# A change to a kernel

A Trainium2 kernel in raw Bass. Each change is traced through the code before it is run; then its result is given, and at the end why.

## The inputs

From the reference program:

~~~python
kernel_name = 'mk_decoder_postln_d2_seqx_r4_7ba172'
~~~

The reference program's inputs, by name, type and shape:

~~~text
x: float32 [8, 256, 256]
ctx_1024: float32 [8, 256, 256]
mask_BxS2_if1: int32 [8, 256]
L0_attn_wq: float32 [256, 256]
L0_attn_wk: float32 [256, 256]
L0_attn_wv: float32 [256, 256]
L0_attn_wg: float32 [256, 256]
L0_attn_wo: float32 [256, 256]
L0_attn_ln_w: float32 [256]
L0_attn_ln_b: float32 [256]
L0_xattn_Wq: float32 [256, 256]
L0_xattn_Wk: float32 [256, 256]
L0_xattn_Wv: float32 [256, 256]
L0_xattn_Wo: float32 [256, 256]
L0_ffn_norm_w: float32 [256]
L0_ffn_router_w: float32 [256, 8]
L0_ffn_w1: float32 [8, 256, 512]
L0_ffn_w3: float32 [8, 256, 512]
L0_ffn_w2: float32 [8, 512, 256]
L1_attn_WQ: float32 [256, 256]
L1_attn_WK: float32 [256, 256]
L1_attn_WV: float32 [256, 256]
L1_attn_WO: float32 [256, 256]
L1_xattn_Wq: float32 [256, 256]
L1_xattn_bq: float32 [256]
L1_xattn_Wk: float32 [256, 256]
L1_xattn_bk: float32 [256]
L1_xattn_Wv: float32 [256, 256]
L1_xattn_bv: float32 [256]
L1_xattn_Wp: float32 [256, 256]
L1_xattn_bp: float32 [256]
L1_ffn_gate_w: float32 [8, 256]
L1_ffn_gate_b: float32 [8]
L1_ffn_w1: float32 [8, 256, 256]
L1_ffn_b1: float32 [8, 256]
L1_ffn_w3: float32 [8, 256, 256]
L1_ffn_b3: float32 [8, 256]
L1_ffn_w2: float32 [8, 256, 256]
L1_ffn_b2: float32 [8, 256]
L1_ffn_ws1: float32 [512, 256]
L1_ffn_bs1: float32 [512]
L1_ffn_ws3: float32 [512, 256]
L1_ffn_bs3: float32 [512]
L1_ffn_ws2: float32 [256, 512]
L1_ffn_bs2: float32 [256]
~~~

## The kernel

This version passes the check below. Parts that the changes do not touch are left out, as marked.

~~~python
from contextlib import ExitStack
import numpy as np
import concourse.bass as bass
from concourse import mybir
F32 = mybir.dt.float32
BF16 = mybir.dt.bfloat16
F16 = mybir.dt.float16
I32 = mybir.dt.int32
ALU = mybir.AluOpType
ACT = mybir.ActivationFunctionType
AX = mybir.AxisListType
P = 128
NB = 8
S = 256
D = 256
H = 16
HD = D // H
KC = D // P
TPB = S // P
NT = NB * TPB
# ... lines 21 to 75 left out
    def __init__(self, eng, sem, base=0, per=0, i=0):
        self.eng, self.sem, self.base, self.per, self.i, self.n = eng, sem, base, per, i, 0
# ... lines 78 to 134 left out
        self.eng, self.sem, self.n = eng, sem, base
# ... lines 136 to 140 left out
STRIPS = 4
ROWS = P // STRIPS
PASSES = 3
def rows_of(r):
    return slice(ROWS * r, ROWS * (r + 1))
# ... lines 146 to 416 left out
def attention_block_0(nc, g, dram):
# ... lines 418 to 425 left out
    with nc.Block(no_gpsimd_drain=True) as block:
        @block.sync
        def _(sp):
            for b in range(NB):
                sp.dma_start(X[:, TPB * b:TPB * (b + 1), :], dram["x"][b].rearrange("(t p) d -> p t d", p=P)).then_inc(g.x_loaded[b], 16)
            for b in range(NB):
                if b >= CTX:
                    R.wait_full(sp, ("xV", b - CTX))
                sp.dma_start(g.CT[b % CTX][:], dram["ctxT"][b]).then_inc(g.context_loaded[b % CTX], 16)
            for c in range(KC):
                R.wait_full(sp, ("sO", NB - 2, c))
            for e in AHEAD:
                sp.dma_start(g.EXPERTS[:, e * 2 * EXPERT // 3:(e + 1) * 2 * EXPERT // 3], dram["wa_0"][e]).then_inc(g.w_loaded, 16)
        @block.gpsimd
        def _(pool):
            pool.dma_start(g.MASKK[:], dram["maskT"]).then_inc(g.mask_loaded, 16)
# ... lines 442 to 445 left out
            pool.dma_start(g.MASKI[:], dram["mask"].partition_broadcast(P)).then_inc(g.mask_loaded, 16)
# ... lines 447 to 499 left out
        def _(act):
            for name, t in (("wq5", g.WF), ("ident", g.IDENT), ("identb", g.IDENTB), ("deck", g.DECK), ("decq", g.DECQ), ("pair", g.PAIR), ("hiddenb", g.HIDB),
                            ("two", g.TWO), ("lnwb", g.LNWB)):
                act.dma_start(t[:], dram[name].partition_broadcast(P) if name == "lnwb" else dram[name]).then_inc(g.loaded[name], 16)
                if name == "wq5":
                    for n in "kv":
                        act.dma_start(g.W[n][:], dram["a0" + n]).then_inc(g.context_w_loaded, 16)
            for n in "qo":
                act.dma_start(g.W[n][:], dram["a0" + n]).then_inc(g.attn_w_loaded, 16)
# ... lines 509 to 588 left out
        def _(dve):
# ... lines 590 to 640 left out
            def quantised_input(b):
                level(dve, chain, g.XN[:], g.INV[:], g.XS[:])
# ... lines 643 to 910 left out
                    project_features(("K", b0), KREF)
                if b2 is not None:
                    project_tokens(("rP", b2), ("rZ", b2), OREF, g.ZQT)
                if b1 is not None:
                    retention_values(b1, 0)
                if b3 is not None:
                    shifts(pe, g, b3)
                if b4 is not None:
                    softmax_values(pe, g, b4, 0)
                if b1 is not None:
                    retention_values(b1, 1)
                if b3 is not None:
                    weight_scores(pe, g, b3, 2)
    g.attended = NB
    g.stats["out"].used = NB
    g.rp_base = g.xb_base = g.km_base = 0
    g.ctx_base = 0
def settle(eng, g):
    eng.sem_inc(g.settled, 1)
E = 8
TILES = 2 * NT + E - 1
XSLOTS = 4
PEELED = 3
SCATTER_LAG = 6
BT = 4
BLOCKS = NT // BT
AHEAD_BLOCKS = 3
QUARTERS = 4
QT = NT // QUARTERS
def moe_layer(nc, g, dram, out, layer):
    with ExitStack() as scope:
        def ab(name, shape, dt=F32):
            return scope.enter_context(nc.sbuf_tensor(f"{name}_{layer}", shape, dt))
        FH = (512, 256)[layer]
        g.FH, g.FC = FH, FH // P
        if layer == 0:
            room = Room(g.EXPERTS)
# ... lines 948 to 954 stand in the diff
            g.GATE = [ab(f"GATE{n}", [P, NT]) for n in range(2)]
        token_statistics(g, ab)
        g.IDX, g.SIDX, g.EXP = ab("IDX", [P, TILES], I32), ab("SIDX", [P, TILES], I32), ab("EXP", [P, TILES], I32)
        if layer == 0:
            g.X0, g.NORMW, g.SQ = ab("X0", [P, NT, D]), ab("NORMW", [P, KC]), ab("SQ", [P, NT])
        else:
            g.BCOL = ab("BCOL", [P, E, 2 * FH // P])
        for turn in range(2 - layer):
            with ExitStack() as buffers:
                route_buffers(nc, g, buffers, layer, turn)
                route_tokens(nc, g, dram, layer, turn)
            with ExitStack() as buffers:
                tile_buffers(nc, g, buffers, layer)
                expert_tiles(nc, g, dram, out, layer, turn)
            g.moe += 1
def token_statistics(g, ab):
    g.TST, g.TMV, g.TVE, g.TRSTD = ab("TST", [P, NT, 6]), ab("TMV", [P, NT, 2]), ab("TVE", [P, NT]), ab("TRSTD", [P, NT])
def route_buffers(nc, g, scope, layer, turn):
    def ab(name, shape, dt=F32):
        return scope.enter_context(nc.sbuf_tensor(f"{name}_{g.moe}", shape, dt))
    g.ZNT = g.ZNT_1 if layer else g.NORMED_T
    if turn:
        room = ab("ROOM", [P, 4 * QT * D])
        g.SQUARES = room[:].rearrange("p (t d) -> p t d", t=NT)
        g.places = quarter_places(room[:]) + quarter_places(g.NORMED.rearrange("p t d -> p (t d)"))
    g.TMAX, g.LOGIT, g.SCORE = ab("TMAX", [P, NT]), ab("LOGIT", [P, NT, E]), ab("SCORE", [P, NT, E])
    g.RANK, g.LEFT, g.TOP = ab("RANK", [P, NT, E]), ab("LEFT", [P, NT, E]), ab("TOP", [P, NT])
    g.CHOSEN, g.BOTH = ab("CHOSEN", [P, 2, NT, E]), ab("BOTH", [P, NT, E], BF16)
    g.PAIRS, g.SUMS = ab("PAIRS", [P, 2, NT, E]), ab("SUMS", [P, 2, NT])
    g.TOTAL, g.TILE, g.UPTO, g.CUM, g.BASE = ab("TOTAL", [P, E]), ab("TILE", [P, E]), ab("UPTO", [P, E, E]), ab("CUM", [P, E]), ab("BASE", [P, E])
    g.PLACE, g.PF, g.PJ = ab("PLACE", [P, NT, E]), ab("PF", [P, 2, NT]), ab("PJ", [P, 2, NT])
    g.PJH, g.PSH = ab("PJH", [P, 2, NT], F16), ab("PSH", [P, 2, NT], F16)
    g.ROW1, g.ROWS1, g.NONE = ab("ROW1", [P, TILES]), ab("ROWS1", [P, TILES]), ab("NONE", [P, TILES])
    g.OJ = ab("OJ", [P, 2, TILES, NT], F16)
    g.OS = room[:, 0:P * NT].bitcast(F16).rearrange("p (n s t) -> p n s t", n=2, t=NT) if turn else ab("OS", [P, 2, P, NT], F16)
    g.LE, g.ENDED = ab("LE", [P, TILES, E]), ab("ENDED", [P, TILES])
    g.LGT = ab("LGT", [P, BT * P])
    if layer == 0:
        g.ZN = g.NORMED
# ... lines 994 to 1000 stand in the diff
        g.CWS, g.CWT = ab("CWS", [P, NT, 3, ROWS], BF16), ab("CWT", [3 * ROWS, NT * P], BF16)
def quarter_places(room):
    room = room.rearrange("p (k n t d) -> p k n t d", k=2, n=2, t=QT)
    return [room[:, k, :, :, :] for k in range(2)]
def tile_buffers(nc, g, scope, layer):
    def ab(name, shape, dt=F32):
        return scope.enter_context(nc.sbuf_tensor(f"{name}_{g.moe}", shape, dt))
    g.YS = ab("YS", [P, XSLOTS, D])
    g.ROWS_T, g.SLT, g.HH = ab("ROWS_T", [P, 2, KC, P]), ab("SLT", [P, 2, g.FC, P]), ab("HH", [P, 2, g.FC, P])
    place = ab("PLACE_G", [P, 4 * QT * D])
    g.BT, g.WCUR = ab("BT", [P, 2, 2 * g.FC]), place[:, 0:2 * KC * 2 * g.FH].rearrange("p (k c n) -> p k c n", k=2, c=KC)
    if layer == 1:
        g.places = quarter_places(place[:]) + quarter_places(ab("PLACE_H", [P, 4 * QT * D])[:])
ROUTE_CONST = E * E + E + P + 2 * TILES + NT
def route_constants():
    rows = [np.tril(np.ones((E, E))).reshape(-1), E - np.arange(E), np.arange(P), np.arange(TILES), NT * P + 1 + np.arange(TILES) % 2]
    same = np.tile(np.concatenate(rows), (P, 1))
    token = np.arange(NT)[None, :] * P + np.arange(P)[:, None] + 1
    return np.concatenate([same, token], axis=1).astype(np.float32)
PLACE_STEPS = 8, 3
def route_tokens(nc, g, dram, layer, turn):
    R, X = g.ring, g.X
    k = g.moe + 1
    first_load = layer == 1 or turn == 0
    gathered = layer == 0 and turn == 1
    FC = 4
    left = range(AHEAD_BLOCKS if layer == 1 else 0, BLOCKS)
    names = [("lg",)] if layer == 1 else []
    for b in left:
        names += [("zT", b, c) for c in range(KC)]
        if b == 1 and layer == 0:
            names += [("lg",)]
    names += [("lt",)]
    if layer == 1:
        for n in range(BLOCKS):
            for f in range(FC):
                names += [("h1", n, f), ("h3", n, f)]
# ... lines 1038 to 1058 left out
    def logits(pe, blocks):
        for c in range(KC):
            for b in blocks:
# ... lines 1062 to 1066 left out
                last = pe.matmul(R.bank(("lg",))[rows_of(b), :], g.RWN[:, c, :], g.ZNT[:, c, BT * P * b:BT * P * (b + 1)], start=(c == 0), stop=(c == KC - 1))
# ... lines 1068 to 1109 left out
    def pieces_of_bias(dve, step):
        dve.wait_ge(g.pieces_loaded, 16)
        step(dve.memset(g.CWS[:], 0.0))
        for j in range(3):
            own = slice(ROWS * j, ROWS * (j + 1))
# ... lines 1115 to 1193 left out
    def shared_vector(dve, step, places):
# ... lines 1195 to 1200 left out
        for n in range(BLOCKS):
            for f in range(FC):
# ... lines 1203 to 1206 left out
                for _ in range(PLACE_STEPS[0] if n == 0 and f == FC - 1 else PLACE_STEPS[1] if n else 0):
                    next(places, None)
            if n == BLOCKS - 1:
                for _ in places:
# ... lines 1211 to 1225 left out
    def shared_tensor(pe):
        def output(n):
            R.wait_all_drained(pe, [("h3", n, f) for f in range(FC)])
            for p in range(BT // 2):
                R.wait_free(pe, ("o", n, p))
                for t in range(2):
                    for f in range(FC):
                        pe.matmul(R.bank(("o", n, p))[:, D * t:D * (t + 1)], g.HT[n % 2][:, f, (2 * p + t) * P:(2 * p + t + 1) * P],
                                  g.W2[:, D * f:D * (f + 1)], start=(f == 0), stop=False)
                    at = (BT * n + 2 * p + t) * P
                    last = pe.matmul(R.bank(("o", n, p))[:, D * t:D * (t + 1)], g.CWT[:, at:at + P], g.B2S[:], start=False, stop=True)
                R.filled(last, ("o", n, p))
        pe.wait_ge(g.shared_loaded, 48)
        pe.wait_ge(g.bias_loaded, 32)
        for n in range(BLOCKS):
            for f in range(FC):
                for which, wt in (("h1", g.W1), ("h3", g.W3)):
                    R.wait_free(pe, (which, n, f))
                    for c in range(KC):
                        at = (c * FC + f) * P
                        last = pe.matmul(R.bank((which, n, f)), wt[:, at:at + P], g.ZNT[:, c, BT * P * n:BT * P * (n + 1)], start=(c == 0), stop=(c == KC - 1))
                    R.filled(last, (which, n, f))
            if n == 0:
                count(pe)
                pe.wait_ge(g.gates_ready, 1)
                for b in range(BLOCKS):
                    R.wait_free(pe, ("gT", b))
                    for t in range(BT):
                        last = pe.matmul(R.bank(("gT", b))[0:3 * ROWS, P * t:P * (t + 1)], g.CWS[:, BT * b + t, :, :].rearrange("p j k -> p (j k)"), g.IDENTB[:], start=True, stop=True)
                    R.filled(last, ("gT", b))
            if n == 1:
                R.wait_all_drained(pe, [("gT", b) for b in range(BLOCKS)])
            if n == BLOCKS - 1:
                lists(pe)
            if n:
                output(n - 1)
        output(BLOCKS - 1)
    with nc.Block(no_gpsimd_drain=True) as block:
# ... lines 1264 to 1270 stand in the diff
                sp.dma_start(g.TRIB[:], dram["earlier"]).then_inc(g.router_loaded, 16)
                if layer == 0:
                    sp.dma_start(g.NORMW[:], dram["normw"]).then_inc(g.router_loaded, 16)
# ... lines 1274 to 1281 stand in the diff
                    sp.dma_start(g.WA[:, e, :, :].rearrange("p c n -> p (c n)"), dram[f"wa_{layer}"][e]).then_inc(g.w_loaded, 16)
                sp.dma_start(g.WB[:, e, :, :].rearrange("p c n -> p (c n)"), dram[f"wb_{layer}"][e]).then_inc(g.w_loaded, 16)
            if layer == 1:
                for b in range(BLOCKS):
                    store_rows(sp, X, b)
            if first_load:
                for e in range(E):
                    load(e)
            if turn:
                token_loads(sp, g, 0)
            sp.wait_ge(g.rows_stored, k * BLOCKS * 16)
        @block.gpsimd
        def _(pool):
            if layer == 0:
                for b in range(BLOCKS):
                    tiles = slice(BT * b, BT * (b + 1))
# ... lines 1298 to 1304 stand in the diff
            pool.wait_ge(g.idx_ready, k)
            pool.wait_ge(g.rows_stored, k * BLOCKS * 16)
            for j in range(XSLOTS):
                gather_rows(pool, g, j)
        @block.scalar
        def _(act):
            for b in left:
                if turn:
                    act.wait_ge(g.g_used, b + 1)
                if layer == 0:
                    for t in range(BT * b, BT * (b + 1)):
                        last = act.activation(g.SQUARES[:, t, :], X[:, t, :], ACT.Square, scale=D ** -0.5, accum_out=g.SQ[:, t:t + 1])
                    last.then_inc(g.squares_summed, 1)
                for c in range(KC):
                    if layer or turn or c == 0:
                        copy_transposed(act, b, c)
            R.wait_full(act, ("lg",))
            R.drained(act.activation(g.LGT[:], R.bank(("lg",)), ACT.Copy), ("lg",))
            if layer == 0:
                for b in range(BLOCKS):
                    act.wait_ge(g.rms_ready, (k - 1) * BLOCKS + b + 1)
                    for t in range(BT * b, BT * (b + 1)):
                        last = act.activation(g.ZN[:, t, :], X[:, t, :], ACT.Copy, scale=g.TRSTD[:, t:t + 1])
                    last.then_inc(g.zn_ready, 1)
                    act.wait_ge(g.zn_ready, (k - 1) * BLOCKS + b + 1)
                    store_rows(act, g.ZN, b)
            act.wait_ge(g.logits_ready, k)
            act.activation(g.SCORE[:], g.LOGIT[:], ACT.Exp).then_inc(g.scores_exp, 1)
            if layer == 1:
                act.wait_ge(g.bias_loaded, 32)
                for n in range(BLOCKS):
                    for f in range(FC):
                        at = n * FC + f
                        R.wait_full(act, ("h1", n, f))
                        R.drained(act.activation(g.SL[:, at % RING, :], R.bank(("h1", n, f)), ACT.Silu, bias=g.BIAS[:, 0, f:f + 1]), ("h1", n, f))
                    if n == 0:
                        for b in range(BLOCKS):
                            R.wait_full(act, ("gT", b))
                            R.drained(act.activation(g.CWT[:, BT * P * b:BT * P * (b + 1)], R.bank(("gT", b))[0:3 * ROWS, :], ACT.Copy), ("gT", b))
        @block.vector
        def _(dve):
            step = Steps(dve, g.dve_step, g.dve_base)
            if k == 1:
                step(dve.memset(g.TPOW[:], -0.5))
            def mean_squares(b):
                tiles = slice(BT * b, BT * (b + 1))
# ... lines 1351 to 1357 stand in the diff
                    dve.tensor_copy(g.RWN[:, :, 0:E], g.RW[:]).then_inc(g.rwn_ready, 1)
            if first_load:
                step(dve.memset(g.RWN[:], 0.0))
            if layer == 1:
                router_weights()
                pieces_of_bias(dve, step)
            if layer == 0 and turn == 0:
                for b in range(BLOCKS):
                    copy_transposed(dve, b, 1)
                    mean_squares(b)
                    if b == 1:
                        router_weights()
            elif layer == 0:
                for b in range(BLOCKS):
                    token_sums(dve, g, step, 0, b)
# ... lines 1373 to 1379 stand in the diff
            logit = g.LOGIT[:].rearrange("p (b t) e -> p b t e", b=BLOCKS)
            if layer == 0:
                dve.wait_ge(g.rms_ready, k * BLOCKS)
                R.drained(dve.tensor_tensor(logit, scores, g.TRSTD[:].rearrange("p (b t) -> p b t", b=BLOCKS).unsqueeze(3).broadcast_to(by_block), ALU.mult), ("lt",))
            else:
                R.drained(dve.tensor_tensor(logit, scores, g.ROW[:].unsqueeze(1).unsqueeze(1).broadcast_to(by_block), ALU.add), ("lt",))
            R.wait_drained(dve, ("lt",))
            step(dve.tensor_reduce(g.TMAX[:], g.LOGIT[:], AX.X, ALU.max))
            dve.tensor_tensor(g.LOGIT[:], g.LOGIT[:], spread(g.TMAX[:]), ALU.subtract).then_inc(g.logits_ready, 1)
            dve.wait_ge(g.logits_ready, k)
            top_two(dve, step)
            if layer == 1:
                chosen_sums(dve, step)
                gates(dve, step)
                step(dve.tensor_tensor(g.SCORE[:], g.SCORE[:], spread(g.TMAX[:]), ALU.mult))
                dve.wait_ge(g.chosen_ready, k)
                step(dve.memset(g.CW[:], 1.0))
                step(dve.tensor_tensor(g.CW[:, :, 0:E], g.SCORE[:], g.BOTH[:], ALU.mult))
                pieces_of_gates(dve, step)
            places = place_pairs(dve, step)
            if layer == 1:
                shared_vector(dve, step, places)
            for _ in places:
                pass
            if layer == 0:
                make_lists(dve, step)
                chosen_sums(dve, step)
                gates(dve, step)
            g.dve_base += step.n
        @block.tensor
        def _(pe):
            for b in left:
                if turn:
                    pe.wait_ge(g.g_used, b + 1)
                for c in range(KC):
                    R.wait_free(pe, ("zT", b, c))
                    for t in range(BT):
                        last = pe.transpose(R.bank(("zT", b, c))[:, P * t:P * (t + 1)], X[:, BT * b + t, P * c:P * (c + 1)], g.IDENT[:])
# ... lines 1418 to 1428 left out
def gather_rows(pool, g, j):
    pool.indirect_dma_start(g.XS[:, j % XSLOTS, :], None, g.rows_dram, bass.IndirectOffsetOnAxis(ap=g.IDX[:, j:j + 1], axis=0)).then_inc(g.xs_loaded[j % XSLOTS], 16)
PIECES = ((0, 2), (2, 4), (4, 8), (8, 12), (12, 16))
def token_loads(sp, g, r):
    sp.wait_ge(g.y_free, XSLOTS + (r + 1) * TILES)
    for k, (first, end) in enumerate(PIECES):
        q, t = divmod(first, QT)
        for n in range(2):
            at = (NT * n + first) * P
            sp.dma_start(g.places[q][:, n, t:t + end - first, :], g.y_dram[at:at + (end - first) * P, :].rearrange("(t p) d -> p t d", p=P)).then_inc(g.g_loaded[k], 16)
def token_sums(dve, g, step, r, q):
    X = g.X
    for k, (first, end) in enumerate(PIECES):
        if first // QT == q:
            dve.wait_ge(g.g_loaded[k], (r + 1) * 32)
            for t in range(first, end):
                last = dve.scalar_tensor_tensor(X[:, t, :], g.places[q][:, 0, t - QT * q, :], g.GATE[0][:, t:t + 1], X[:, t, :], ALU.mult, ALU.add)
            step(last)
            for t in range(first, end):
                last = dve.scalar_tensor_tensor(X[:, t, :], g.places[q][:, 1, t - QT * q, :], g.GATE[1][:, t:t + 1], X[:, t, :], ALU.mult, ALU.add)
    last.then_inc(g.g_used, 1)
def quarter_statistics(dve, g, step, r, q):
    X, own, tiles = g.X, range(QT * q, QT * (q + 1)), slice(QT * q, QT * (q + 1))
# ... lines 1452 to 1460 left out
def quarter_root(pool, g, layer, q):
    tiles = slice(QT * q, QT * (q + 1))
    pool.wait_ge(g.fvar_ready, layer * QUARTERS + q + 1)
    pool.tensor_tensor(g.TRSTD[:, tiles], g.TVE[:, tiles], g.TPOW[:, tiles], ALU.pow).then_inc(g.frstd_ready, 1)
def quarter_normalised(dve, g, layer, q):
    X = g.X
    dve.wait_ge(g.frstd_ready, layer * QUARTERS + q + 1)
    for t in range(QT * q, QT * (q + 1)):
        ins = dve.tensor_scalar(X[:, t, :], X[:, t, :], g.TMV[:, t, 0:1], g.TRSTD[:, t:t + 1], ALU.subtract, ALU.mult)
        if t % 2:
            ins.then_inc(g.final_ready, 1)
def expert_tiles(nc, g, dram, out, layer, turn):
# ... lines 1473 to 1477 left out
    assert LOOPED % XSLOTS == 0 and XSLOTS % 2 == 0 and PEELED >= 2
    def turns(slot):
        return (TILES - slot + XSLOTS - 1) // XSLOTS
    def each_tile(eng, body, extra):
        for c in range(PEELED):
            body(0, c)
        with eng.Fori(0, LOOPED // XSLOTS) as i:
            for v in range(XSLOTS):
# ... lines 1486 to 1490 left out
    def tile(i, c):
        return i * XSLOTS + c
    def slot_use(i, c, slot):
        return i + (c // XSLOTS + r * turns(slot))
    with nc.Block(no_gpsimd_drain=True) as block:
        @block.gpsimd
        def _(pool):
            def residual(q):
                tiles = slice(QT * q, QT * (q + 1))
# ... lines 1500 to 1503 left out
            def gather(j):
                pool.wait_ge(g.t_full, base + j - XSLOTS + 1)
# ... lines 1506 to 1508 left out
            def scatter(j):
# ... lines 1510 to 1512 left out
                pool.indirect_dma_start(g.y_dram, bass.IndirectOffsetOnAxis(ap=g.SIDX[:, j:j + 1], axis=0), g.YS[:, j % XSLOTS, :], None).then_inc(g.y_stored[j % XSLOTS], 16)
            def landed(j):
                pool.wait_ge(g.y_stored[j % XSLOTS], (slot_use(0, j, j % XSLOTS) + 1) * 16)
                pool.sem_inc(g.y_free, 1)
            for j in range(TILES + SCATTER_LAG):
                if XSLOTS <= j < TILES:
# ... lines 1519 to 1529 left out
        def _(sp):
            if layer == 0 and turn == 1:
                sp.wait_ge(g.t_full, base + 2 * XSLOTS)
                for n in "kvqo":
                    sp.dma_start(g.W[n][:], dram["a1" + n]).then_inc(g.one_loaded, 16)
                for name, t in (("rowmask", g.RM), ("block", g.BLK)):
                    sp.dma_start(t[:], dram[name]).then_inc(g.one_loaded, 16)
                sp.dma_start(g.LB[:], dram["linb"].partition_broadcast(P)).then_inc(g.one_loaded, 16)
                for n in "qkvp":
                    sp.dma_start(g.LW[n][:], dram["l" + n]).then_inc(g.one_loaded, 16)
            if layer == 1:
                token_loads(sp, g, r)
                for j in range(NT // 2):
                    sp.wait_ge(g.final_ready, NT // 2 + j + 1)
                    sp.dma_start(out.rearrange("b (t p) d -> p (b t) d", p=P)[:, 2 * j:2 * j + 2, :], X[:, 2 * j:2 * j + 2, :]).then_inc(g.stored, 16)
                sp.wait_ge(g.stored, 16 * (NT // 2))
        @block.scalar
        def _(act):
# ... lines 1548 to 1568 left out
            def results(i, c):
                slot = c % XSLOTS
# ... lines 1571 to 1580 left out
            if r == 0:
                act.sem_inc(g.y_free, XSLOTS)
            each_tile(act, body, 2)
        @block.vector
        def _(dve):
            def weights(i, c):
# ... lines 1587 to 1606 left out
            def body(i, c):
                if there(i, c):
                    weights(i, c)
# ... lines 1610 to 1622 left out
        def _(pe):
            def expert(i, c):
                return pe.value_load(g.EXP[0:1, bass.ds(tile(i, c), 1)], min_val=0, max_val=E - 1)
            def weights(w, e, c, n0, n1):
                return w[:, bass.ds(e, 1), c, n0:n1].rearrange("p a n -> p (a n)")
            def rows(i, c):
                slot = c % XSLOTS
# ... lines 1630 to 1632 left out
                for n in range(KC):
                    last = pe.transpose(T[c % 2][:, P * n:P * (n + 1)], g.XS[:, slot, P * n:P * (n + 1)], g.IDENT[:])
# ... lines 1635 to 1646 left out
            def outputs(i, c, e):
# ... lines 1648 to 1651 left out
                for f in range(FC):
                    last = pe.matmul(O[c % 2][:, 0:D], g.HH[:, c % 2, f, :], weights(g.WB, e, f, 0, D), start=(f == 0), stop=(f == FC - 1))
# ... lines 1654 to 1710 left out
        if b2 is not None:
            names += [("sO", b2, 0), ("sO", b2, 1)]
        if b3 is not None:
            names += [("lQ", b3)]
    names += [("zT", AHEAD_BLOCKS - 1, c) for c in range(KC)]
    return names
def transposed_ahead(pe, g, b):
    R = g.banks
    pe.wait_ge(g.normed, BT // TPB * (b + 1))
    for c in range(KC):
        R.wait_free(pe, ("zT", b, c))
        for t in range(BT):
            last = pe.transpose(R.bank(("zT", b, c))[:, P * t:P * (t + 1)], g.X[:, BT * b + t, P * c:P * (c + 1)], g.IDENT[:])
        R.filled(last, ("zT", b, c))
def copied_ahead(act, g, b):
    R = g.banks
    for c in range(KC):
        R.wait_full(act, ("zT", b, c))
        R.drained(act.activation(g.ZNT_1[:, c, BT * P * b:BT * P * (b + 1)], R.bank(("zT", b, c)), ACT.Copy), ("zT", b, c))
def attention_block_1(nc, g, dram):
    R, X = g.banks, g.X
    R.plan(tenants_1(), 1)
    g.hidden = lambda b: g.HIDB[:]
    g.queries = lambda b: g.QS[b % 2]
    g.keys = lambda b: g.KS[b % 2]
    g.values = lambda b: g.VS[b % 2]
    g.padded = False
    KV = P + HPC
    GROUPS = TPB * H
    def tiles(b):
        return X[:, TPB * b:TPB * (b + 1), :]
    with nc.Block(no_gpsimd_drain=True) as block:
        @block.sync
        def _(sp):
            token_loads(sp, g, 1)
            for b in range(NB):
                if b >= SLOTS:
# ... lines 1748 to 1753 stand in the diff
            def residual(b):
                pool.wait_ge(g.x1_ready, b + 1)
                pool.tensor_tensor(g.XP[b % 2][:], g.XB[b % 2][:], g.LB[:, 3:4, :].broadcast_to([P, TPB, D]), ALU.add).then_inc(g.xp_ready, 1)
            for q in range(2):
                quarter_root(pool, g, 0, q)
            for turn in range(NB + 4):
                b0, b1, b2, b3, b4 = stages(turn, 5)
                if b1 is not None:
                    later_weights(pool, g, b1, 2, 0)
                    later_weights(pool, g, b1, 1, 0)
                    later_weights(pool, g, b1, 0, 1)
                if b3 is not None:
                    residual(b3)
                if b1 is not None:
                    later_weights(pool, g, b1, 1, 1)
                if b4 is not None:
                    inverse_root(pool, g, "two", b4)
                if turn in (1, 2):
                    quarter_root(pool, g, 0, turn + 1)
                if b0 is not None:
                    later_weights(pool, g, b0, 2, 1)
                if b1 is not None:
                    inverse_root(pool, g, "one", b1)
                if b0 is not None:
                    later_weights(pool, g, b0, 0, 0)
        @block.scalar
        def _(act):
            act.wait_ge(g.v_cleared, 1)
            def exponent(b, t, shifted, done):
                act.wait_ge(shifted, b + 1)
                act.activation(t[:], t[:], ACT.Exp).then_inc(done, 1)
            for turn in range(NB + 5):
                b0, b1, b2, b3, b4, b5 = stages(turn, 6)
                if b1 is not None:
                    copy_bank(act, g, ("K", b1), g.KS[b1 % 2][:])
                    copy_values(act, g, ("V", b1), g.VS[b1 % 2])
                if b0 is not None:
# ... lines 1791 to 1823 left out
        def _(dve):
# ... lines 1825 to 1891 left out
            def linear_out(b):
# ... lines 1893 to 1896 left out
                if b:
                    dve.wait_ge(g.normed, b)
                R.drained(dve.tensor_tensor(g.YP[:], R.bank(name).rearrange("p (t d) -> p t d", t=TPB), g.XP[b % 2][:], ALU.add), name)
                R.wait_drained(dve, name)
            def linear_norm(b):
                centred(dve, g, "two", b, g.YP, tiles(b)).then_inc(g.normed, 1)
# ... lines 1903 to 1963 left out
        def _(pe):
# ... lines 1965 to 2014 left out
            for turn in range(NB + 5):
# ... lines 2016 to 2018 left out
                if b0 is not None:
                    pe.wait_ge(g.final_ready, b0 + 1)
# ... lines 2021 to 2077 left out
def build(nc, dram, out):
    with ExitStack() as ctx:
        g = Buffers()
        def sb(name, shape, dt=F32):
            return ctx.enter_context(nc.sbuf_tensor(name, shape, dt))
        def sem(name):
            return ctx.enter_context(nc.semaphore(name))
        def slots(name, shape, dt=F32):
            return [sb(f"{name}{s}", shape, dt) for s in range(SLOTS)]
        psum = ctx.enter_context(nc.psum_tensor("psum", [P, 8, 512], F32))
# ... lines 2088 to 2092 left out
        g.shift_ready, g.gates_made, g.cleared, g.vr_cleared, g.pad_ready, g.mid_ready = (sem(n) for n in ("shift_ready", "gates_made", "cleared", "vr_cleared", "pad_ready", "mid_ready"))
        g.context_loaded, g.context_w_loaded = [sem(f"context_loaded{k}") for k in range(CTX)], sem("context_w_loaded")
        g.attended = 0
        (g.x1_ready, g.xp_ready, g.v_cleared, g.k_shifted, g.q_shifted, g.k_exp, g.q_exp, g.k_ready) = (sem(n) for n in
            ("x1_ready", "xp_ready", "v_cleared", "k_shifted", "q_shifted", "k_exp", "q_exp", "k_ready"))
        g.one_loaded = sem("one_loaded")
        g.o_drained = [sem("output0_drained"), sem("output1_drained")]
        g.X = sb("X", [P, NT, D])
        g.IDENT = sb("IDENT", [P, P])
        g.IDENTB, g.HIDB, g.TWO, g.PAIR, g.HALF = sb("IDENTB", [P, P], BF16), sb("HIDB", [P, P], BF16), sb("TWO", [P, P], BF16), sb("PAIR", [P, 2]), sb("HALF", [P, NB])
        g.x_loaded = [sem(f"x_loaded{b}") for b in range(NB)]
        names = ("wq5", "deck", "decq", "ident", "identb", "pair", "hiddenb", "two", "lnwb")
        g.loaded = {n: sem(f"{n}_loaded") for n in names}
        g.ws_ready = sem("ws_ready")
        g.xstat_ready = sem("xstat_ready")
        g.xvar_ready = sem("xvar_ready")
        g.xrstd_ready = sem("xrstd_ready")
        g.xq_ready = sem("xq_ready")
        g.mask_loaded = sem("mask_loaded")
        g.attn_w_loaded = sem("attn_w_loaded")
        g.settled = sem("settled")
        g.pool_step = sem("pool_step")
        g.dve_step = sem("dve_step")
        g.masked, g.weights_masked = [sem(f"masked{n}") for n in range(PASSES)], [sem(f"weights_masked{n}") for n in range(PASSES)]
        g.pv_done = sem("pv_done")
        g.zstat_ready = sem("zstat_ready")
        g.zq_ready = sem("zq_ready")
        g.residual_ready = sem("residual_ready")
        g.stored = sem("stored")
        g.router_loaded = sem("router_loaded")
        g.bias_loaded = sem("bias_loaded")
        g.pieces_loaded = sem("pieces_loaded")
        g.squares_summed, g.squares_ready, g.rwn_ready, g.tables_ready = (sem(n) for n in ("squares_summed", "squares_ready", "rwn_ready", "tables_ready"))
        g.rms_ready = sem("rms_ready")
        g.fvar_ready = sem("fvar_ready")
        g.frstd_ready = sem("frstd_ready")
        g.zn_ready = sem("zn_ready")
        g.logits_ready = sem("logits_ready")
# ... lines 2131 to 2137 stand in the diff
        g.w_loaded = sem("w_loaded")
        g.shared_loaded = sem("shared_loaded")
        g.rows_stored = sem("rows_stored")
        g.chosen_ready = sem("chosen_ready")
        g.onehot_ready = sem("onehot_ready")
        g.t_full, g.t_drained = sem("t_full"), sem("t_drained")
        g.h1_full, g.h3_full, g.o_full = sem("h1_full"), sem("h3_full"), sem("o_full")
        g.silu_ready, g.hb_ready, g.hh_ready, g.w_ready = sem("silu_ready"), sem("hb_ready"), sem("hh_ready"), sem("w_ready")
        g.y_ready, g.y_free, g.g_used = sem("y_ready"), sem("y_free"), sem("g_used")
        g.xs_loaded = [sem(f"xs_loaded{n}") for n in range(XSLOTS)]
        g.y_stored = [sem(f"y_stored{n}") for n in range(XSLOTS)]
        g.g_loaded, g.idx_ready = [sem(f"g_loaded{n}") for n in range(len(PIECES))], sem("idx_ready")
        g.pv_base, g.o_base, g.rstd_base, g.exp_base = WEIGHTS, 1, 0, 0
        g.moe = g.scopes = 0
        g.TPOW = sb("TPOW", [P, NT])
        g.rows_dram = nc.dram_tensor("rows", (NT * P, D), F32, kind="Internal").ap()
        g.y_dram = nc.dram_tensor("results", (2 * NT * P + 2, D), F32, kind="Internal").ap()
        with ExitStack() as weights:
            g.SHARED_01 = weights.enter_context(nc.sbuf_tensor("SHARED_01", [P, 2 * NT * D], F32))
            g.GATE = [weights.enter_context(nc.sbuf_tensor(f"GATE{n}_01", [P, NT], F32)) for n in range(2)]
            with ExitStack() as experts:
                g.EXPERTS = experts.enter_context(nc.sbuf_tensor("EXPERTS", [P, E * EXPERT], F32))
                with ExitStack() as scope:
                    setup_buffers(nc, g, scope)
# ... lines 2162 to 2168 stand in the diff
            moe_layer(nc, g, dram, out, 1)
EXPERT = 3 * KC * 512
class Room:
    def __init__(self, region, first=0):
        self.region, self.at = region, first
    def __call__(self, name, shape, dt=F32):
        size = int(np.prod(shape[1:])) // (1 if dt == F32 else 2)
        part = self.region[:, self.at:self.at + size]
        assert self.at + size <= self.region.shape[1], name
        self.at += size
        part = part if dt == F32 else part.bitcast(dt)
        if len(shape) == 2:
            return part
        names = "abcd"[:len(shape) - 1]
        return part.rearrange(f"p ({' '.join(names)}) -> p {' '.join(names)}", **{n: k for n, k in zip(names, shape[1:])})
def shared_places(g):
    shared = g.SHARED_01
    g.NORMED = shared[:, 0:NT * D].rearrange("p (t d) -> p t d", t=NT)
    g.NORMED_T = shared[:, NT * D:2 * NT * D].rearrange("p (c t) -> p c t", c=KC)
    at = 0
    def part(size):
        nonlocal at
        at += size
        return shared[:, at - size:at]
    g.W = {n: part(KC * D).rearrange("p (c d) -> p c d", c=KC) for n in "qkvo"}
    g.LW = {n: part(KC * D).rearrange("p (c d) -> p c d", c=KC) for n in "qkvp"}
    g.LB, g.BLK, g.RM = part(4 * D).rearrange("p (n d) -> p n d", n=4), part(P), part(2 * HPC).rearrange("p (n h) -> p n h", n=2)
def linear_buffers(nc, g, scope):
    def ab(name, shape, dt=F32):
# ... lines 2198 to 2204 stand in the diff
    g.stats = {kind: statistics(g, ab, kind) for kind in ("one", "two")}
    g.LT, g.QXT, g.LOT = (ab(n, [P, KC, S]) for n in ("LT", "QXT", "LOT"))
    g.KE, g.QE, g.QN, g.YL, g.YP = (ab(n, [P, TPB, D]) for n in ("KE", "QE", "QN", "YL", "YP"))
    g.XP = [ab(f"XP{p}", [P, TPB, D]) for p in range(2)]
    g.GK, g.GQ = ab("GK", [P, TPB * H]), ab("GQ", [P, TPB * H])
    g.VA, g.KVS = [ab(f"VA{p}", [P, TPB, KC, P + 1]) for p in range(2)], ab("KVS", [P, KC, P + HPC])
    g.DI = ab("DI", [P, TPB, KC, HPC])
def statistics(g, ab, kind):
    s = Buffers()
    s.parts, s.mean, s.var, s.root = ab("PARTS" + kind, [P, TPB, 6]), ab("MEAN" + kind, [P, TPB, 2]), ab("VAR" + kind, [P, TPB]), ab("ROOT" + kind, [P, TPB])
    s.var_ready, s.root_ready, s.used = g.var_done[kind], g.root_done[kind], 0
    return s
def softmax_buffers(g, ab):
    g.QS = [ab(f"QS{p}", [P, KC, 2, S]) for p in range(2)]
    g.XB = [ab(f"XB{p}", [P, TPB, D]) for p in range(3)]
    g.MX, g.MP, g.MT = ab("MX", [P, TPB, KC, 2, STRIPS]), ab("MP", [P, TPB, H, ROWS], BF16), ab("MT", [P, STRIPS, S], BF16)
    g.LATE = ab("LATE", [P, NB * S])
    g.OTS = g.LATE[:, 0:STRIPS * S].rearrange("p (q t) -> p q t", q=STRIPS)
    g.OTT = g.LATE[:, STRIPS * S:STRIPS * S + KC * S].rearrange("p (c t) -> p c t", c=KC)
    g.YS = g.LATE[:, STRIPS * S + KC * S:NB * S].rearrange("p (t d) -> p t d", t=TPB)
    g.YF, g.RC, g.XT = ab("YF", [P, TPB, D]), ab("RC", [P, TPB, H]), ab("XT", [P, KC, S])
def setup_buffers(nc, g, scope):
    def ab(name, shape, dt=F32):
        return scope.enter_context(nc.sbuf_tensor(name, shape, dt))
    room, other = Room(g.EXPERTS), Room(g.SHARED_01)
    g.KS, g.VS = room("KS", [P, NB, KC, S]), room("VS", [P, NB, TPB, H, PAD])
    g.PTR = room("PTR", [P, PASSES, STRIPS, 2 * S])
    g.KR, g.QR, g.VR = room("KR", [P, KC, S]), room("QR", [P, KC, 2, S]), room("VR", [P, TPB, H, PAD])
    g.W = {n: room(f"W{n}", [P, KC, D]) for n in "qkvo"}
    softmax_buffers(g, ab)
    g.CT = [room(f"CT{k}", [P, KC, S]) for k in range(CTX)]
    g.LNWB, g.XQ, g.XQT = room("LNWB", [P, 2, D]), other("XQ", [P, TPB, D], BF16), other("XQT", [P, KC, S], BF16)
    shared, g.OTR, g.DECK = other("SHARED", [P, SHARED]), other("OTR", [P, STRIPS, S]), other("DECK", [P, KC, S])
    g.stats = {kind: statistics(g, ab, kind) for kind in ("y", "z", "mid", "out")}
    g.WQB = ab("WQB", [P, KC, 5 * D], BF16)
    g.DECQ = ab("DECQ", [P, KC, 2, S])
    g.ONES, g.MEAN = ab("ONES", [P, P]), ab("MEAN", [P, P])
    g.CP = ab("CP", [P, NB, SC], BF16)
    g.PADK, g.MASKK = ab("PADK", [P, NB, TPB]), ab("MASKK", [P, NB, TPB], I32)
    (g.WS, g.IW, g.SW, g.XM2, g.XVE, g.XRSTD, g.INV, g.XS, g.IW3) = (ab(n, [P, k])
        for n, k in (("WS", 5), ("IW", 5), ("SW", 5), ("XM2", NB), ("XVE", NB), ("XRSTD", NB), ("INV", TPB), ("XS", TPB), ("IW3", 3)))
# ... lines 2246 to 2256 left out
def layouts(a):
# ... lines 2258 to 2280 left out
    of = gamma[(np.arange(KC)[None, :] * HPC + head[:, None])]
# ... lines 2282 to 2287 left out
    m["two"] = mybir_bf16(np.repeat((np.arange(P) % ROWS < 2).astype(f)[:, None], P, axis=1))
# ... lines 2289 to 2296 left out
    m["router_0"], m["normw"] = chunks(a["L0_ffn_router_w"]), np.ascontiguousarray(a["L0_ffn_norm_w"].reshape(KC, P).T)
    m["router_1"], m["gate_b"] = chunks(a["L1_ffn_gate_w"].T), a["L1_ffn_gate_b"]
    m["bshared"] = np.stack([a[f"L1_ffn_bs{n}"].reshape(-1, P) for n in (1, 3)]).transpose(2, 0, 1)
    m["b13"] = np.concatenate([a["L1_ffn_b1"], a["L1_ffn_b3"]], axis=1).reshape(E, -1, P).transpose(2, 0, 1)
    m["b2"] = np.zeros((3, ROWS, D), f)
    for i in range(3):
        m["b2"][:, (E + 1) * i:(E + 1) * (i + 1)] = np.concatenate([a["L1_ffn_b2"], a["L1_ffn_bs2"][None]])
    m["b2"] = m["b2"].reshape(3 * ROWS, D)
# ... lines 2305 to 2313 left out
def kernel(**inputs):
# ... lines 2315 to 2318 left out
    dram = {k: nc.dram_tensor(f"in_{k}", v.shape, mybir.dt.from_np(v.dtype), kind="ExternalInput").ap() for k, v in arrays.items()}
    out = nc.dram_tensor("out", (NB, S, D), F32, kind="ExternalOutput").ap()
    build(nc, dram, out)
    r = run_bass_kernel_spmd(nc, [{f"in_{k}": v for k, v in arrays.items()}], core_ids=[0])
    return r.results[0]["out"]
~~~

## The check

Each version is built for the chip and then run in the instruction-level simulator with its race detector on. The run must end, and the outputs must be finite and agree with the reference within bounds. A version can fail by a data race, a semaphore race, a deadlock, NaN or inf, wrong values, a read of memory that it has not written, or a refusal by the build. The simulator fills memory that was never written with NaN and refuses most reads of bytes that still belong to an earlier tile.

## Change 1, to the kernel above

~~~diff
--- before.py
+++ after.py
@@ -948,7 +948,8 @@
             g.WA, g.WB = room("WA", [P, E, KC, 2 * FH]), room("WB", [P, E, FH // P, D])
         else:
             g.WA, g.WB = ab("WA", [P, E, KC, 2 * FH]), ab("WB", [P, E, FH // P, D])
-        g.RW, g.RWN, g.ROW, g.XS = ab("RW", [P, KC, E]), ab("RWN", [P, KC, ROWS]), ab("ROW", [P, E]), ab("XS", [P, XSLOTS, D])
+        g.RW = ab("RW", [P, KC, E]) if layer == 0 else g.RW_1
+        g.RWN, g.ROW, g.XS = ab("RWN", [P, KC, ROWS]), ab("ROW", [P, E]), ab("XS", [P, XSLOTS, D])
         g.CONST, g.TRIB = ab("CONST", [P, ROUTE_CONST]), ab("TRIB", [P, 2, P], BF16)
         g.ROWN, g.TILEN, g.TOKEN = ab("ROWN", [P, P, NT], F16), ab("TILEN", [P, TILES, NT], F16), ab("TOKEN", [P, NT], F16)
         if layer == 1:
@@ -994,7 +995,6 @@
         if turn == 0:
             g.SQUARES = g.ZN
     else:
-        g.W1, g.W3, g.W2 = ab("W1", [P, KC * 4 * P]), ab("W3", [P, KC * 4 * P]), ab("W2", [P, 4 * D])
         g.HT = [ab(f"HT{u}", [P, 4, 4 * P]) for u in range(2)]
         g.SL, g.BIAS, g.CW = ab("SL", [P, RING, 4 * P]), ab("BIAS", [P, 2, 4]), ab("CW", [P, NT, E + 1])
         g.B2, g.B2S, g.B2L = ab("B2", [3 * ROWS, D]), ab("B2S", [3 * ROWS, D], BF16), ab("B2L", [3 * ROWS, D], BF16)
@@ -1264,7 +1264,8 @@
         @block.sync
         def _(sp):
             if first_load:
-                sp.dma_start(g.RW[:], dram[f"router_{layer}"]).then_inc(g.router_loaded, 16)
+                if layer == 0:
+                    sp.dma_start(g.RW[:], dram["router_0"]).then_inc(g.router_loaded, 16)
                 if layer == 1:
                     sp.dma_start(g.ROW[:], dram["gate_b"].partition_broadcast(P)).then_inc(g.router_loaded, 16)
                 sp.dma_start(g.CONST[:], dram["route"]).then_inc(g.router_loaded, 16)
@@ -1274,8 +1275,6 @@
             if layer == 1:
                 sp.dma_start(g.BIAS[:], dram["bshared"]).then_inc(g.bias_loaded, 16)
                 sp.dma_start(g.B2[:], dram["b2"]).then_inc(g.pieces_loaded, 16)
-                for t, name in ((g.W1, "ws1"), (g.W3, "ws3"), (g.W2, "ws2")):
-                    sp.dma_start(t[:], dram[name]).then_inc(g.shared_loaded, 16)
                 sp.dma_start(g.BCOL[:], dram["b13"]).then_inc(g.bias_loaded, 16)
             def load(e):
                 if layer == 1 or e not in AHEAD:
@@ -1298,7 +1297,7 @@
                     pool.wait_ge(g.squares_ready, (k - 1) * BLOCKS + b + 1)
                     pool.tensor_tensor(g.TRSTD[:, tiles], g.SQ[:, tiles], g.TPOW[:, tiles], ALU.pow).then_inc(g.rms_ready, 1)
             if first_load:
-                pool.wait_ge(g.router_loaded, (4 if layer == 0 else 8) * 16)
+                pool.wait_ge(g.router_loaded, (4 if layer == 0 else 7) * 16)
                 pool.tensor_copy(g.TOKEN[:], token)
                 pool.tensor_copy(g.TILEN[:], tile_number.unsqueeze(2).broadcast_to([P, TILES, NT]))
                 pool.tensor_copy(g.ROWN[:], row_number.unsqueeze(2).broadcast_to([P, P, NT])).then_inc(g.tables_ready, 1)
@@ -1351,7 +1350,7 @@
                 dve.wait_ge(g.squares_summed, (k - 1) * BLOCKS + b + 1)
                 dve.tensor_scalar(g.SQ[:, tiles], g.SQ[:, tiles], RMS_EPS, None, ALU.add).then_inc(g.squares_ready, 1)
             def router_weights():
-                dve.wait_ge(g.router_loaded, (4 if layer == 0 else 8) * 16)
+                dve.wait_ge(g.router_loaded if layer == 0 else g.rw_loaded, (4 if layer == 0 else 1) * 16)
                 if layer == 0:
                     dve.tensor_tensor(g.RWN[:, :, 0:E], g.RW[:], g.NORMW[:].unsqueeze(2).broadcast_to([P, KC, E]), ALU.mult).then_inc(g.rwn_ready, 1)
                 else:
@@ -1373,7 +1372,7 @@
                     if b:
                         mean_squares(b - 1)
                 mean_squares(BLOCKS - 1)
-            dve.wait_ge(g.router_loaded, (4 if layer == 0 else 8) * 16)
+            dve.wait_ge(g.router_loaded, (4 if layer == 0 else 7) * 16)
             R.wait_full(dve, ("lt",))
             by_block = [P, BLOCKS, BT, E]
             scores = R.bank(("lt",)).rearrange("p (t b e) -> p b t e", t=BT, b=BLOCKS)[:, :, :, 0:E]
@@ -1748,6 +1747,10 @@
                     R.wait_full(sp, ("lV", b - SLOTS))
                     R.wait_full(sp, ("lK", b - SLOTS))
                 sp.dma_start(g.CT[b % SLOTS][:], dram["ctxT"][b]).then_inc(g.ctx_loaded[b % SLOTS], 16)
+            sp.wait_ge(g.final_ready, NB)
+            sp.dma_start(g.RW_1[:], dram["router_1"]).then_inc(g.rw_loaded, 16)
+            for t, name in ((g.W1, "ws1"), (g.W3, "ws3"), (g.W2, "ws2")):
+                sp.dma_start(t[:], dram[name]).then_inc(g.shared_loaded, 16)
         @block.gpsimd
         def _(pool):
             pool.wait_ge(g.one_loaded, 11 * 16)
@@ -2131,7 +2134,7 @@
         g.scores_exp = sem("scores_exp")
         g.gates_ready = sem("gates_ready")
         g.final_ready = sem("final_ready")
-        g.normed = sem("normed")
+        g.normed, g.rw_loaded = sem("normed"), sem("rw_loaded")
         g.lin_loaded = sem("lin_loaded")
         g.lin_ready = sem("lin_ready")
         g.ctx_loaded = [sem(f"ctx_loaded{s}") for s in range(SLOTS)]
@@ -2162,7 +2165,11 @@
                     attention_block_0(nc, g, dram)
                 shared_places(g)
                 moe_layer(nc, g, dram, out, 0)
-            g.ZNT_1 = g.SHARED_01[:, 0:KC * NT * P].rearrange("p (c n) -> p c n", c=KC)
+            later = weights.enter_context(nc.sbuf_tensor("LATER_01", [P, 8 * QT * D], F32))
+            g.places = quarter_places(later[:, 0:4 * QT * D]) + quarter_places(later[:, 4 * QT * D:8 * QT * D])
+            room = Room(later)
+            g.ZNT_1 = room("ZNT_1", [P, KC, NT * P])
+            g.W1, g.W3, g.W2, g.RW_1 = room("W1", [P, KC * 4 * P]), room("W3", [P, KC * 4 * P]), room("W2", [P, 4 * D]), room("RW_1", [P, KC, E])
             with ExitStack() as scope:
                 linear_buffers(nc, g, scope)
                 attention_block_1(nc, g, dram)
@@ -2198,7 +2205,6 @@
         return scope.enter_context(nc.sbuf_tensor(name + "_1", shape, dt))
     softmax_buffers(g, ab)
     token_statistics(g, lambda name, shape: ab(name + "_N", shape))
-    g.places = quarter_places(ab("PLACE_I", [P, 4 * QT * D])[:]) + quarter_places(ab("PLACE_J", [P, 4 * QT * D])[:])
     g.PTS = ab("PTS", [P, PASSES, STRIPS, 2 * S])
     g.KS, g.VS = [ab(f"KS{p}", [P, KC, S]) for p in range(2)], [ab(f"VS{p}", [P, TPB, H, PAD]) for p in range(2)]
     g.CT = [ab(f"CT{k}", [P, KC, S]) for k in range(SLOTS)]
~~~

### Trace

1. The hunks, in order.
- 948: layer 1 takes `g.RW` from `g.RW_1`; layer 0 still allocates it.
- 994: W1, W3 and W2 leave the layer-1 route buffers.
- 1264: SP loads RW for layer 0 only (`router_loaded`).
- 1274: the three `shared_loaded` DMAs leave this block.
- 1298: Pool waits for 7*16 on `router_loaded`.
- 1351: DVE `router_weights` waits on `rw_loaded`, 16.
- 1373: DVE waits for 7*16.
- 1748: SP, at the end of `attention_block_1`, waits `final_ready` >= NB and issues RW_1, W1, W3, W2.
- 2131: new semaphore `rw_loaded`.
- 2162: new tensor LATER_01 [P, 8*QT*D]; `g.places`, ZNT_1, W1, W3, W2 and RW_1 are views of it.
- 2198: PLACE_I and PLACE_J disappear.

2. Layout of LATER_01. QT = 16/4 = 4, so it has 8*4*256 = 8192 floats, 32 KiB. Each `quarter_places` takes 4096 floats and returns two views of 2*4*256 = 2048: places[0] is 0..2047, [1] is 2048..4095, [2] is 4096..6143, [3] is 6144..8191. The room gives ZNT_1 2*2048 = 4096 floats (0..4095), W1 4096..5119, W3 5120..6143, W2 6144..7167 and RW_1 7168..7183. The assertion `self.at + size <= self.region.shape[1]` holds, since 7184 <= 8192. The shape [P, KC, NT*P] becomes `p (a b) -> p a b` with a=2, b=2048, equal to the old view. The two-dimensional ones come back as plain slices, so `wt[:, at:at + P]` is valid. Legal.

3. Can SP overwrite places[2] or [3] while DVE still reads them? SP waits `g.final_ready` >= 8. In `quarter_normalised`, four tiles per quarter increment on odd t, so 2 per quarter: 2, 4, 6, 8. The count 8 comes from quarter 3, t = 15. That instruction normalises X after `token_sums` of quarter 3 has added into X, and it waits for `frstd_ready`, which follows `fvar_ready` from the statistics. DVE is a strict FIFO by the Trainium skill's page on TensorE (queue depths), so quarter 2's reads come before too. The reads of places finish before the count reaches 8. Closed by `sp.wait_ge(g.final_ready, NB)`.

4. Can the new DMAs meet the earlier `token_loads` DMAs into the same bytes? Two DMAs on one queue are not ordered by the queue, as the Trainium skill's DMA page says; a completion semaphore is needed. DVE waits `g.g_loaded[k], (r + 1) * 32` for each piece before summing it. With r = 1 that is 64: two loads of 16 for r = 0 and two for r = 1. All five pieces are thereby complete before quarter 3's sums end, and `final_ready` carries that to SP. Closed.

5. Is the `final_ready` wait able to hang or be met by other increments? Quarters 2 and 3 need g_loaded, issued first by SP, and context loads, issued before the wait. PE itself waits `g.final_ready, b0 + 1` up to 8, so 8 is reached in this block. The next increments come from layer 1's expert phase, whose store waits start at NT//2 + 1 = 9. No increment beyond 8 occurs here.

6. ZNT_1 now covers places[0] and [1]. `copied_ahead` writes ZNT_1 on ACT during `attention_block_1`. Can it land while DVE reads places? The call sites are left out. The old ZNT_1 view began at SHARED_01 float 0, where `shared_places` puts W["q"] (0..511); block 0, c=0 wrote exactly 0..511. A correct version therefore had this copy after the last use of those weights, for batch 7. That PE work waits for `final_ready` 8. `tenants_1` also puts the ("zT", ...) names after all turns. ACT's `R.wait_full` on zT then follows PE, which followed DVE. The same chain protects 0..4095 of LATER_01. SP's new DMAs write 4096..7183, disjoint from it.

7. Writers under each name before the first read. W1, W3, W2: three DMAs give `shared_loaded` 48 and PE has `pe.wait_ge(g.shared_loaded, 48)`. RW_1: one DMA, 16 on `rw_loaded`, and DVE waits (1)*16 before `dve.tensor_copy(g.RWN[:, :, 0:E], g.RW[:])`. The DMAs may be in flight over the Block's end, but LATER_01 lives in `weights`, so the bytes are not freed. ZNT_1: blocks 0..2 come from `copied_ahead`, block 3 from `left = range(3, 4)` with `copy_transposed`. Full.

8. `router_loaded` count. Layer 0: RW, CONST, TRIB, NORMW, 4*16. Layer 1: ROW, CONST, TRIB, 3*16, total 7*16 = 112. Pool and DVE both wait for 112. Is anything read by DVE before its moved-off wait? `router_weights` reads RW only and `pieces_of_bias` waits for `pieces_loaded`; ROW is read after the 7*16 wait. Turn 1 of layer 0 keeps 4*16. A further wait in lines 1038 to 1109 cannot be checked, since those are left out.

9. Does the new tensor's address clash with something in flight? LATER_01 takes the room of EXPERTS, freed after layer 0. SP's load into it first waits `g.y_free` for XSLOTS + 2*39 tiles, which Pool raises only in `landed`; all expert matmuls that fed those results have ended. The contents are then DMA-written before any read. Pieces 0..4 cover all 16 tiles, so no place is read unwritten.

10. Space in the linear phase: 32 KiB in, two of 16 KiB out, growth 0. Layer 1 grows, so it is added up in bytes.
- Base: X 16384, IDENT 512, three BF16 squares 768, PAIR, HALF and TPOW 104, SHARED_01 32768, GATE 128, LATER_01 32768: 83432.
- Layer: WA 32768, WB 16384, RWN 256, ROW 32, XS 4096, CONST 294*4 = 1176, TRIB 512, ROWN 4096, TILEN 1248, TOKEN 32, GATE 128, statistics 640, index lists 468, BCOL 128: 61964. Sum 145396.
- Route: the common buffers up to LGT come to 20496 (OS 8192, OJ 2496, LGT 2048, LE and ENDED 1404, the rest 6356).
- Route, layer 1: HT 16384, BIAS and CW 608, B2 group 2048, CWS and CWT 7168, and SL = RING * 2048.

11. Sum of the route phase without SL: 145396 + 20496 + 26208 = 192100. The limit is about 208 KiB (Trainium skill, SBUF page), leaving about 20,700 for SL and padding. RING of 4 needs 8192 and RING of 8 needs 16384, leaving about 4,300; RING of 10 would barely fit. RING's value is in left-out lines, as are lines 2088 to 2092, so this closes only for a ring of ordinary depth.

12. Tile phase: 145396 + YS 4096 + ROWS_T, SLT, HH 6144 + PLACE_G and PLACE_H 32768 + BT 32 = 188436. It fits. WCUR needs 2*2*512 = 2048 floats of PLACE_G's 4096. Fits too.

13. The extra semaphore: the core has 256, of which some are reserved. The total cannot be counted from the printed names and lists, since some are left out. In `moe_layer` 1 nothing else writes LATER_01, because `tile_buffers` rebinds `g.places` to PLACE_G and PLACE_H before `token_loads(sp, g, r)`.

14. Weighing. No printed line gives a certain fault. The riskiest new access is the DMA of W1, W3, W2 and RW_1 over the bytes of places[2] and [3], closed by `sp.wait_ge(g.final_ready, NB)`. Next is ACT's early write of ZNT_1 over places[0] and [1], closed by PE's own wait for `final_ready` before batch 7. What remains is the space in the layer-1 route phase, dependent on RING, and an unseen wait on `router_loaded`. The forecast is that the version passes.

Verdict before the run: it passes the check (chance of passing: 86 in 100).

### Result

The version passed the check. It also gave the right result on a Trainium2 chip.

## Why change 1 passed

A near version failed with a data race:

~~~text
RaceCondition: Single-core race (core 0)
WRITE(SHARED_01) without proper synchronization with prior op READ(SHARED_01) which is DVE instruction #1235, but this WRITE is only synchronized with DVE instructions through #1230. The current op is SDMA packets on HWDGE queue of SP (qSPDynamicHW) engines 0,1,2,3,4,5,6,7,8,9,10,11,12,13,14,15 (#76 on engine 0).
Prior Instruction I-9006 : DVE TensorTensor wait:S[place_full2]>=99 out=[dt.float32@VA1_1_set:[[516, 128], [129, 4], [1, 128]]] in=[dt.float32@psum_set+1024:[[4096, 128], [1, 512]], dt.float32@SHARED_01_set+4608:[[8192, 128], [0, 2], [1, 256]]] op=AluOpType.add  update:S[place_drained2]++1
[cut]
~~~

From that version to this one:

~~~diff
--- before.py
+++ after.py
@@ -1748,4 +1748,5 @@
                     R.wait_full(sp, ("lK", b - SLOTS))
                 sp.dma_start(g.CT[b % SLOTS][:], dram["ctxT"][b]).then_inc(g.ctx_loaded[b % SLOTS], 16)
+            sp.wait_ge(g.final_ready, NB)
             sp.dma_start(g.RW_1[:], dram["router_1"]).then_inc(g.rw_loaded, 16)
             for t, name in ((g.W1, "ws1"), (g.W3, "ws3"), (g.W2, "ws2")):
@@ -2165,5 +2166,7 @@
                 shared_places(g)
                 moe_layer(nc, g, dram, out, 0)
-            room = Room(g.SHARED_01)
+            later = weights.enter_context(nc.sbuf_tensor("LATER_01", [P, 8 * QT * D], F32))
+            g.places = quarter_places(later[:, 0:4 * QT * D]) + quarter_places(later[:, 4 * QT * D:8 * QT * D])
+            room = Room(later)
             g.ZNT_1 = room("ZNT_1", [P, KC, NT * P])
             g.W1, g.W3, g.W2, g.RW_1 = room("W1", [P, KC * 4 * P]), room("W3", [P, KC * 4 * P]), room("W2", [P, 4 * D]), room("RW_1", [P, KC, E])
@@ -2203,5 +2206,4 @@
     softmax_buffers(g, ab)
     token_statistics(g, lambda name, shape: ab(name + "_N", shape))
-    g.places = quarter_places(ab("PLACE_I", [P, 4 * QT * D])[:]) + quarter_places(ab("PLACE_J", [P, 4 * QT * D])[:])
     g.PTS = ab("PTS", [P, PASSES, STRIPS, 2 * S])
     g.KS, g.VS = [ab(f"KS{p}", [P, KC, S]) for p in range(2)], [ab(f"VS{p}", [P, TPB, H, PAD]) for p in range(2)]
~~~

The rule, from the code: SP may refill bytes only after their last readers. The riskiest writes are the four late DMAs of W1, W3, W2 and RW_1, floats 4096 to 7183 of LATER_01, over `places[2]` and `places[3]`. DVE reads those in `token_sums`. `sp.wait_ge(g.final_ready, NB)` holds them: 8 is reached only at t = 15 of quarter 3, after those sums, which themselves waited for `g_loaded` 64.

The near version put the room in SHARED_01 and had no such wait. There W and LW fill floats 0 to 4095, and LB fills 4096 to 5119. W1 would land on exactly LB's 4096 to 5119. The message names a DVE add reading `SHARED_01_set+4608`, which is `g.LB[:, 2, :]`, and a write from SP's queue synchronized with DVE only through #1230, while the reader is #1235. It names SHARED_01 as the tensor written, but not the view; W1 is the only one of the late loads whose range covers float 4608.

The new `later` tensor keeps LB and the weights in SHARED_01, out of reach of the late loads, and PLACE_I and PLACE_J move into it. The separate tensor protects LB. Whether the wait alone would have saved the near version was not run.

The trace in hindsight. The forecast was right. Step 3 decided it, with step 4 for the earlier DMAs; steps 2 and 7 set out the ranges and writers. Step 6 is false in "puts the ("zT", ...) names after all turns": the printed line appends only `AHEAD_BLOCKS - 1`, block 2; the places of blocks 0 and 1 are left out. Its conclusion rests on left-out call sites and on inference from the old layout. Steps 8, 11 and 13 also leaned on unprinted lines; the pass settles the unseen `router_loaded` wait, RING's space and the semaphore total for this check. The sums of steps 10 to 12 recount correctly. The trace did not say that LB stays out of the late loads' reach.

To carry over. When later loads are moved earlier into a shared region, list every view of those bytes with its offsets, and for each check that a wait before the DMA covers its last read, including small constants such as LB.
